# A change to a kernel

A Trainium2 kernel in raw Bass. Each change is traced through the code before it is run; then its result is given, and at the end why.

## The inputs

From the reference program:

~~~python
kernel_name = 'mk_conv_seq_d4_conv_nhwc768_r2_ee526c'
~~~

The reference program's inputs, by name, type and shape:

~~~text
x: float32 [2, 64, 64, 384]
L0_conv_w1: float32 [2, 8, 48, 48]
L0_conv_b1: float32 [2, 8, 48]
L0_conv_w2: float32 [2, 8, 48, 48]
L0_conv_b2: float32 [2, 8, 48]
L1_conv_ln1_g: float32 [384]
L1_conv_ln1_b: float32 [384]
L1_conv_ln2_g: float32 [384]
L1_conv_ln2_b: float32 [384]
L1_conv_w1: float32 [2, 8, 48, 48]
L1_conv_b1: float32 [2, 8, 48]
L1_conv_w2: float32 [2, 8, 48, 48]
L1_conv_b2: float32 [2, 8, 48]
L1_conv_mlp_w1: float32 [384, 1536]
L1_conv_mlp_b1: float32 [1536]
L1_conv_mlp_w2: float32 [1536, 384]
L1_conv_mlp_b2: float32 [384]
L2_conv_w1r: float32 [48, 48]
L2_conv_w1i: float32 [48, 48]
L2_conv_b1: float32 [48, 2]
L2_conv_w2r: float32 [48, 48]
L2_conv_w2i: float32 [48, 48]
L2_conv_b2: float32 [48, 2]
L3_conv_w1: float32 [8, 48, 48, 2]
L3_conv_b1: float32 [8, 48, 2]
L3_conv_w2: float32 [8, 48, 48, 2]
L3_conv_b2: float32 [8, 48, 2]
~~~

## The kernel

This version passes the check below. Parts that the changes do not touch are left out, as marked.

~~~python
from contextlib import ExitStack
import concourse.bass as bass
from concourse import mybir
ALU = mybir.AluOpType
ACT = mybir.ActivationFunctionType
F32 = mybir.dt.float32
F32R = mybir.dt.float32r
P = 128
BATCH, SIDE, CHANNELS = 2, 64, 384
BLOCKS, BLOCK = 8, 48
PAIR = 2 * BLOCK
PAIRS = CHANNELS // PAIR
ROWPAIRS = SIDE * SIDE // P
CHUNK = 4
CHUNKS = ROWPAIRS // CHUNK
HALF = SIDE // 2
HIDDEN = 4 * CHANNELS
KC, HC = CHANNELS // P, HIDDEN // P
TOKENS = 4 * P
TILES = BATCH * SIDE * SIDE // TOKENS
LAG = 2
WPART = 2 * CHANNELS
WPARTS = KC * HIDDEN // WPART
# ... lines 24 to 27 left out
(C_D1, C_ID, C_D2, C_D2A, C_D2B, C_D5, C_D5A, C_D5B, C_D6) = [P * n for n in range(9)]
C_D5P, C_D5P0, C_SIGN = 9 * P, 11 * P, 13 * P
C_COLS = 13 * P + 5
ROWS = PAIR + 1
SECOND, BIAS = ROWS, ROWS + PAIR
W_COLS = BIAS + 1
# ... lines 34 to 40 stand in the diff
        self.index, self.kh = index, kh
        self.forward, self.inverse = forward, inverse
        self.act, self.shrink, self.norm = act, shrink, norm
        if kh == SIDE:
            self.groups = [(0, 1, 1, [(0, SIDE, C_D2A, [0]), (SIDE, SIDE, C_D2B, [0])],
                            [(0, 0, C_D5A, P, 0, True, False), (1, 0, C_D5B, P, 0, False, True)])]
# ... lines 47 to 56 left out
        self.units = index * 2 * PAIRS
# ... lines 58 to 64 left out
def first_of(i):
    return isinstance(i, int) and i == 0
# ... lines 67 to 70 left out
    layers, base = [], 0
    for index, (kh, fwd, inv, act, shrink, norm) in enumerate([
            (SIDE, 1.0, 1.0 / (SIDE * SIDE), ACT.Relu, True, False),
            (HALF, 1.0 / SIDE, 1.0 / SIDE, ACT.Gelu, False, True),
            (SIDE, 1.0 / SIDE, 1.0 / SIDE, ACT.Relu, True, False),
            (SIDE, 1.0 / SIDE, 1.0 / SIDE, ACT.Relu, True, False)]):
# ... lines 77 to 79 left out
def build(nc, x, consts, spectral, ln1, lncol_in, cols, w1, w2, b2, out):
    layers = make_layers()
    with ExitStack() as ctx:
        def sb(name, shape):
            return ctx.enter_context(nc.sbuf_tensor(name, shape, F32))
# ... lines 85 to 88 left out
        after = [nc.dram_tensor(f"after_{n}", (BATCH, SIDE * SIDE, CHANNELS), F32).ap() for n in range(4)]
        layer_in = [x, after[0], after[2], after[3]]
        layer_out = [after[0], after[1], after[3], out]
        UNIT = ROWPAIRS * PAIR
        const = sb("const", [P, C_COLS])
        lnrow = sb("lnrow", [P, 2, CHANNELS])
        lncol = sb("lncol", [P, PAIRS, 2])
        gcol = sb("gcol", [P, 2])
        b2row = sb("b2row", [P, CHANNELS])
        colp = sb("colp", [P, HC + 2 * KC])
        stat = sb("stat", [P, 2, 4, 6])
        mv = sb("mv", [P, BATCH * ROWPAIRS, 2])
        rstd = sb("rstd", [P, BATCH * ROWPAIRS])
        mv2 = sb("mv2", [P, 2, 4, 2])
        rstd2 = sb("rstd2", [P, 2, 4])
        power = sb("power", [P, BATCH * ROWPAIRS])
        eps = sb("eps", [P, BATCH * ROWPAIRS])
        counts = sb("counts", [P, 4])
        w1h, w1l = sbr("w1h", [P, KC * HIDDEN]), sbr("w1l", [P, KC * HIDDEN])
        w2h, w2l = sbr("w2h", [P, KC * HIDDEN]), sbr("w2l", [P, KC * HIDDEN])
# ... lines 109 to 115 stand in the diff
            zs = sb("zs", [P, 2, 4 * PAIR])
            zf = sb("zf", [P, 2, 2, 2 * P])
            h = sb("h", [P, 2, 2, 2 * P])
            clamp = sb("clamp", [P, 4 * PAIR])
            u = sb("u", [P, 2, 2, 2 * PAIR])
            v = sb("v", [P, SIDE, 2, HALF])
            vt = sb("vt", [P, 2, CHUNK * PAIR])
# ... lines 123 to 141 stand in the diff
        F6_BANKS = (M2_BANK, F5_BANK)
        TURN_BANKS, MM1_BANKS, MM2_BANKS = (6, 7), (4, 5), (0, 1, 2, 3)
        s_const, s_wts = sem("s_const"), sem("s_wts")
        x_loaded = [[sem(f"x_loaded{b}{part}") for part in range(HALVES)] for b in range(BATCH)]
        stored = [sem("stored0"), sem("stored1")]
        w_loaded, w_ready = sem("w_loaded"), sem("w_ready")
        f1_done, t_done, f2_done, m1_done = sem("f1_done"), sem("t_done"), sem("f2_done"), sem("m1_done")
# ... lines 149 to 151 left out
        vt_ready, res_ready = sem("vt_ready"), sem("res_ready")
        t2_done, zs_ready = sem("t2_done"), sem("zs_ready")
        gcol_ready, shifted = sem("gcol_ready"), sem("shifted")
        centred, gained, ln_step, sum_ready = sem("centred"), sem("gained"), sem("ln_step"), sem("sum_ready")
        st_done, mv_ready, rs_step, rstd_ready = sem("st_done"), sem("mv_ready"), sem("rs_step"), sem("rstd_ready")
        wpart_loaded, wpart_high, wpart_low = sem("wpart_loaded"), sem("wpart_high"), sem("wpart_low")
        m_loaded = [sem("m_loaded0"), sem("m_loaded1")]
        m_stored = [sem("m_stored0"), sem("m_stored1")]
        st2_done, mv2_ready, rs2_step, rstd2_ready = sem("st2_done"), sem("mv2_ready"), sem("rs2_step"), sem("rstd2_ready")
        xh_ready, skip_ready = sem("xh_ready"), sem("skip_ready")
        turned, mt_ready, mt_high, mt_low = sem("turned"), sem("mt_ready"), sem("mt_high"), sem("mt_low")
        mm1_done, g_ready, g_high, g_low = sem("mm1_done"), sem("g_ready"), sem("g_high"), sem("g_low")
        mm2_done, om_ready = sem("mm2_done"), sem("om_ready")
        def basis(col, width=P):
            return const[:, col:col + width]
        def wpart(first, second, n):
# ... lines 168 to 182 stand in the diff
        @block.sync
        def _(sp):
            sp.dma_start(const[:, :], consts).then_inc(s_const, 16)
            def load_weights(L, i):
                sp.dma_start(wstage[0:ROWS, :, :],
# ... lines 188 to 194 stand in the diff
                    for part in range(HALVES):
                        load_half(L, 0, 0, part)
                    load_weights(L, 0)
                    for part in range(HALVES):
                        load_half(L, 1, 0, part)
                if L.index == 0:
                    split_loads()
                def body(i, last):
                    if not last or following:
# ... lines 204 to 228 stand in the diff
                    m = n % WPARTS
                    if n < WPARTS:
                        src = w1[m // 2 * P:(m // 2 + 1) * P, m % 2 * WPART:(m % 2 + 1) * WPART]
                    else:
# ... lines 233 to 243 stand in the diff
                            sp.dma_start(xm[:, r], tile_view(after[1], 2 * i + (2 + r))).then_inc(m_loaded[r], 16)
# ... lines 245 to 255 stand in the diff
            def f1(L, b, i, k):
                if L.norm:
                    pe.wait_ge(centred, CHUNKS * b + k + 1 + i * (2 * CHUNKS))
                    src = xn
# ... lines 260 to 266 stand in the diff
                    r = CHUNK * k + j
                    mm = pe.matmul(ps[0:PAIR, F1_BANKS[k % 2], j * P:(j + 1) * P],
                                   src[:, r * PAIR:(r + 1) * PAIR], basis(C_D1), start=True, stop=True)
                mm.then_inc(f1_done, 1)
            def post(L, b, i, t, beside):
                base = CHUNKS * (L.units + b)
                if t == 0:
                    pe.wait_ge(v_ready, L.chain + (b + 1) * L.n + i * (2 * L.n))
                    if beside:
                        pe.wait_ge(y_ready, base + 2 * CHUNKS - 1 + i * (2 * CHUNKS))
                if t < CHUNKS:
                    for j in range(CHUNK):
                        r = 2 * (CHUNK * t + j)
                        mm = pe.transpose(ps[:, TT_BANKS[t % 2], j * PAIR:(j + 1) * PAIR],
                                          v[0:PAIR, r:r + 2].rearrange("p a b c -> p (a b c)"),
                                          ident[0:PAIR, 0:PAIR])
                    mm.then_inc(tt_done, 1)
                k = t - 1
                if k >= 0:
                    pe.wait_ge(vt_ready, base + k + 1 + i * (2 * CHUNKS))
                    if k >= 2:
# ... lines 288 to 293 stand in the diff
                if before:
                    post(*before, 0, True)
                for t in range(L.n + STAGES - 1):
                    k = t - 5
                    if 0 <= k < L.n:
# ... lines 299 to 301 left out
                        for half, pos, col, width, to, first, final in L.groups[k][4]:
                            mm = pe.matmul(ps[0:PAIR, F5_BANK, to:to + width],
                                           u[:, k % 2, half, pos * PAIR:(pos + 1) * PAIR],
                                           basis(col, width), start=first, stop=final)
                        mm.then_inc(f5_done, 1)
                    k = t - 4
                    if 0 <= k < L.n:
                        pe.wait_ge(h_ready, 2 * (done + k + 1) + i * (2 * step))
                        if k == 0 and before:
                            pb = before
                            pe.wait_ge(res_ready, CHUNKS * (pb[0].units + pb[1] + 1) + pb[2] * (2 * CHUNKS))
                        npos = L.groups[k][2]
                        to = ps[:, M2_BANK, 0:npos * 2 * PAIR].rearrange("p (a q n c) -> p a q n c", a=2, q=npos, n=2)
                        for pos in range(npos):
                            for n in range(2):
                                mm = pe.matmul(to[:, :, pos, n], h[0:ROWS, k % 2, n, pos * P:(pos + 1) * P],
                                               w[0:ROWS, n, SECOND:BIAS].rearrange("p (a c) -> p a c", a=2),
                                               start=True, stop=True)
                        mm.then_inc(m2_done, 1)
# ... lines 321 to 331 left out
                    if 0 <= k < L.n:
# ... lines 333 to 337 left out
                        mm.then_inc(t2_done, 1)
                    k = t - 1
                    if 0 <= k < L.n:
# ... lines 341 to 343 left out
                        src = z[:, k % 2, :].rearrange("p (s n c) -> p s n c", n=2, c=BLOCK)
                        for ri in range(2):
                            for p0, rows, col, slots in L.groups[k][3]:
                                stop = slots[-1] + 1
                                by = slots[1] - slots[0] if len(slots) > 1 else 1
                                mm = pe.matmul(to[p0:p0 + rows, :, :, ri], basis(col + ri * SIDE, rows),
                                               src[:, slots[0]:stop:by], start=True, stop=True)
                        mm.then_inc(f2_done, 1)
                    k = t
                    if k < L.n:
                        if k == 0:
                            if L.norm:
                                pe.wait_ge(shifted, b + 1 + i * 2)
                            else:
                                pe.wait_ge(y_ready, CHUNKS * (L.units + b + 1) + i * (2 * CHUNKS))
                        s0, slots = L.groups[k][0:2]
                        for j in range(slots):
                            mm = pe.transpose(ps[:, T_BANK, j * PAIR:(j + 1) * PAIR],
                                              y[0:PAIR, s0 + j].rearrange("p a b -> p (a b)"),
                                              ident[0:PAIR, 0:PAIR])
                        mm.then_inc(t_done, 1)
                    if before and t < len(POST_BESIDE):
                        for p in POST_BESIDE[t]:
                            post(*before, p, True)
# ... lines 368 to 377 stand in the diff
                    chain(L, 0, i, before if before[0] else None, (L, 1, i))
                    chain(L, 1, i, (L, 0, i), after if after[0] else None)
                iterate(pe, PAIRS, body)
                if not following:
# ... lines 382 to 396 stand in the diff
                    if n >= 2:
                        pe.wait_ge(g_ready, HC * r + n - 1 + i * (2 * HC))
                    for k in range(KC):
                        at = slice(k * HIDDEN + n * P, k * HIDDEN + (n + 1) * P)
                        for m, (a, b) in enumerate([(w1h, mth), (w1h, mtl), (w1l, mth)]):
                            mm = pe.matmul(ps[:, MM1_BANKS[n % 2], :], a[:, at], b[:, r, k, :],
                                           start=k == 0 and m == 0, stop=k == KC - 1 and m == 2)
                    mm.then_inc(mm1_done, 1)
                def second(r, i, n):
                    pe.wait_ge(g_low, HC * r + n + 1 + i * (2 * HC))
                    if n == 0:
                        wait_past(pe, om_ready, 4 * r + i * 8)
                    at = slice(n * CHANNELS, (n + 1) * CHANNELS)
                    for j in range(4):
                        part = slice(j * P, (j + 1) * P)
                        for m, (a, b) in enumerate([(gh, w2h), (gh, w2l), (gl, w2h)]):
                            mm = pe.matmul(ps[:, MM2_BANKS[j], 0:CHANNELS], a[:, n % 4, part], b[:, at],
                                           start=n == 0 and m == 0, stop=n == HC - 1 and m == 2)
                        if n == HC - 1:
                            mm.then_inc(mm2_done, 1)
                def tile(r, i, following):
                    for t in range(HC + LAG):
                        if t < HC:
                            first(r, i, t)
                        if t == TURN_AT and following:
                            turn(*following)
                        if t >= LAG:
                            second(r, i, t - LAG)
# ... lines 425 to 431 stand in the diff
            token_mlp()
            spectral_layer(layers[2], None, layers[3])
            spectral_layer(layers[3], layers[2], None)
        @block.scalar
        def _(act):
            def f1(L, b, i, k):
                act.wait_ge(f1_done, CHUNKS * (L.units + b) + k + 1 + i * (2 * CHUNKS))
                r = 2 * CHUNK * k
                to = y[0:PAIR].rearrange("p k a r -> p r a k")[:, r:r + 2 * CHUNK]
                src = ps[0:PAIR, F1_BANKS[k % 2], :].rearrange("p (r a k) -> p r a k", a=2, k=HALF)
                if not L.norm:
                    act.activation(to, src, ACT.Copy).then_inc(y_ready, 1)
# ... lines 444 to 446 left out
                act.activation(to, src, ACT.Identity, scale=gcol[0:PAIR, 0:1]).then_inc(y_ready, 1)
                if k == CHUNKS - 1:
                    act.wait_ge(y_ready, CHUNKS * (L.units + b + 1) + i * (2 * CHUNKS))
                    act.activation(y[0:PAIR, 0, 0, :], y[0:PAIR, 0, 0, :], ACT.Identity,
                                   bias=gcol[0:PAIR, 1:2]).then_inc(shifted, 1)
            def post(L, b, i, t):
                if t < CHUNKS:
# ... lines 454 to 459 stand in the diff
                if before:
                    post(*before, 0)
                for t in range(L.n + STAGES - 1):
                    k = t - 5
                    if 0 <= k < L.n:
                        act.wait_ge(f5_done, done + k + 1 + i * step)
                        s0, slots = L.groups[k][0:2]
                        act.activation(v[0:PAIR].rearrange("p r a k -> p k a r")[:, s0:s0 + slots],
                                       ps[0:PAIR, F5_BANK, 0:slots * P].rearrange("p (k a r) -> p k a r", a=2, r=SIDE),
                                       ACT.Copy, scale=L.inverse).then_inc(v_ready, 1)
                    k = t - 3
                    if 0 <= k < L.n:
                        act.wait_ge(m1_done, done + k + 1 + i * step)
                        width = L.groups[k][2] * P
                        for n in range(2):
                            act.activation(h[0:ROWS, k % 2, n, 0:width],
                                           ps[0:ROWS, M1_BANK, n * 2 * P:n * 2 * P + width],
                                           L.act, bias=w[0:ROWS, n, BIAS:W_COLS]).then_inc(h_ready, 1)
                    k = t - 2
                    if 0 <= k < L.n:
                        act.wait_ge(t2_done, done + k + 1 + i * step)
                        width = L.groups[k][2] * P
                        act.activation(zf[0:PAIR, k % 2, :, 0:width],
                                       ps[0:PAIR, T2_BANK, :].rearrange("p (n m) -> p n m", n=2)[:, :, 0:width],
                                       ACT.Copy).then_inc(zf_ready, 1)
                    k = t
                    if k < L.n:
                        act.wait_ge(t_done, done + k + 1 + i * step)
                        n = L.groups[k][1] * PAIR
                        act.activation(z[:, k % 2, 0:n], ps[:, T_BANK, 0:n], ACT.Copy).then_inc(z_ready, 1)
                    if before and t < len(POST_BESIDE):
                        for p in POST_BESIDE[t]:
                            post(*before, p)
# ... lines 493 to 501 stand in the diff
                        f1(L, 0, 0, k)
                def body(i, last):
                    before = (previous, 1, PAIRS - 1) if first_of(i) else (L, 1, i - 1)
                    after = (L, 0, i + 1) if not last else (following, 0, 0)
                    chain(L, 0, i, before if before[0] else None, (L, 1, i))
                    chain(L, 1, i, (L, 0, i), after if after[0] else None)
                iterate(act, PAIRS, body)
                if not following:
# ... lines 510 to 521 stand in the diff
                    act.activation(g[:, n % 2, :], ps[:, MM1_BANKS[n % 2], :], ACT.Gelu,
                                   bias=colp[:, n:n + 1]).then_inc(g_ready, 1)
                    act.wait_ge(g_ready, HC * r + n + 1 + i * (2 * HC))
                    act.activation(gh[:, n % 4, :], g[:, n % 2, :], ACT.Copy).then_inc(g_high, 1)
                def tile(r, i, following):
                    for t in range(HC):
                        first(r, i, t)
                        if t == TURN_AT and following:
                            turn(*following)
# ... lines 531 to 541 stand in the diff
        @block.vector
        def _(dve):
            def chain(L, b, i, before, extra):
                done = L.chain + b * L.n
                step = 2 * L.n
                shrunk = done if L.index == 0 else done - 2 * PAIRS * layers[1].n
                if before:
                    post(*before, 0)
                for t in range(L.n + STAGES - 1):
                    k = t - 4
                    if 0 <= k < L.n:
# ... lines 553 to 558 left out
                        for half in range(2):
                            rows = slice(half * SIDE, (half + 1) * SIDE)
                            for ri in range(2):
                                at = slice(ri * n, (ri + 1) * n)
                                to = u[ri * SIDE:(ri + 1) * SIDE, k % 2, half, 0:n]
                                if L.shrink:
                                    ins = dve.tensor_tensor(to, ps[rows, M2_BANK, at], clamp[rows, at], ALU.subtract)
                                else:
                                    ins = dve.tensor_copy(to, ps[rows, M2_BANK, at])
                        ins.then_inc(u_ready, 1)
                    k = t - 1
                    if 0 <= k < L.n:
                        dve.wait_ge(f2_done, done + k + 1 + i * step)
                        n = L.groups[k][2] * 2 * PAIR
                        dve.tensor_scalar(zs[:, k % 2, 0:n], ps[:, F2_BANK, 0:n],
                                          L.forward, None, ALU.mult).then_inc(zs_ready, 1)
# ... lines 575 to 579 left out
            def split(n):
                dve.wait_ge(wpart_high, n + 1)
                dve.tensor_tensor(wpart(w1l, w2l, n), wraw[:, :], wpart(w1h, w2h, n),
                                  ALU.subtract).then_inc(wpart_low, 1)
            def aggregate(b, part):
                n = ROWPAIRS // HALVES
                dve.wait_ge(st_done, (2 * PAIRS - 1 + b) * ROWPAIRS)
                for r in range(b * ROWPAIRS + part * n, b * ROWPAIRS + (part + 1) * n):
                    dve.bn_aggr(mv[:, r, :], st[:, r].rearrange("p a b -> p (a b)")).then_inc(mv_ready, 1)
            def centre(b, i, k):
                if k % HALF_CHUNKS == 0:
                    dve.wait_ge(x_loaded[b][k // HALF_CHUNKS], 16 * (PAIRS + 1) + i * 16)
                if k == 0:
                    if first_of(i):
                        dve.wait_ge(mv_ready, (b + 1) * ROWPAIRS)
                        dve.wait_ge(rstd_ready, b + 1)
                    if b == 1 or not first_of(i):
                        dve.wait_ge(f1_done, CHUNKS * (layers[1].units + b) + i * (2 * CHUNKS))
# ... lines 598 to 604 stand in the diff
                base = CHUNKS * (L.units + b)
                k = t - 1
                if k == 0:
                    if L.norm:
                        dve.wait_ge(sum_ready, b + 1 + i * 2)
                    else:
                        for part in range(HALVES):
                            dve.wait_ge(x_loaded[b][part], 16 * (PAIRS * L.index + 1) + i * 16)
                    if not (L.index == 0 and first_of(i)):
                        dve.wait_ge(stored[b], 32 * PAIRS * L.index + i * 32)
# ... lines 615 to 627 stand in the diff
                            for n in range(CHUNKS // 2)}
# ... lines 629 to 641 stand in the diff
                    before = (previous, 1, PAIRS - 1) if first_of(i) else (L, 1, i - 1)
                    chain(L, 0, i, before if before[0] else None, first)
                    chain(L, 1, i, (L, 0, i), second)
                iterate(dve, PAIRS, body)
# ... lines 646 to 678 stand in the diff
                        dve.wait_ge(mm2_done, 4 * r + j + 1 + i * 8)
                        dve.tensor_tensor(om[:, r, j, :], ps[:, MM2_BANKS[j], 0:CHANNELS], xm[:, r, j, :],
                                          ALU.add).then_inc(om_ready, 1)
                def tile(r, i, following):
                    for t in range(HC):
                        split_hidden(r, i, t)
                        if following:
                            if t == TURN_AT - 5:
                                statistics(*following)
# ... lines 688 to 701 stand in the diff
            token_mlp()
            spectral_layer(layers[2], None, layers[3])
            spectral_layer(layers[3], layers[2], None)
        @block.gpsimd
        def _(pool):
# ... lines 707 to 713 stand in the diff
                real = C_SIGN + (1 if L.act == ACT.Gelu else 0)
                imag = SECOND + BLOCK
                src, to = wstage[0:ROWS], w[0:ROWS]
                pool.tensor_tensor(to[:, :, 0:BLOCK], src[:, :, 0:BLOCK],
                                   const[0:ROWS, C_SIGN:C_SIGN + 1].unsqueeze(1).to_broadcast([ROWS, 2, BLOCK]),
                                   ALU.mult).then_inc(w_ready, 1)
                pool.tensor_copy(to[:, :, BLOCK:ROWS], src[:, :, BLOCK:ROWS]).then_inc(w_ready, 1)
                pool.tensor_scalar(to[:, :, SECOND:imag], src[:, :, SECOND:imag], const[0:ROWS, real:real + 1], None,
                                   ALU.mult).then_inc(w_ready, 1)
                if L.act == ACT.Gelu:
                    pool.tensor_scalar(to[:, :, imag:BIAS], src[:, :, imag:BIAS],
                                       const[0:ROWS, C_SIGN + 2:C_SIGN + 3], None, ALU.mult).then_inc(w_ready, 1)
                else:
                    pool.tensor_copy(to[:, :, imag:BIAS], src[:, :, imag:BIAS]).then_inc(w_ready, 1)
                pool.tensor_copy(to[:, :, BIAS:], src[:, :, BIAS:]).then_inc(w_ready, 1)
            def norm_columns(i):
                if not first_of(i):
                    pool.wait_ge(shifted, i * 2)
# ... lines 732 to 738 stand in the diff
                shift = lnrow[:, 1:2, bass.ds(i * PAIR, PAIR)].to_broadcast([P, ROWPAIRS, PAIR])
                pool.wait_ge(centred, CHUNKS * (b + 1) + i * (2 * CHUNKS))
                pool.wait_ge(stored[b], 32 * PAIRS + i * 32)
                pool.tensor_tensor(rv, xo, gain, ALU.mult).then_inc(gained, 1)
                pool.wait_ge(gained, b + 1 + i * 2)
                pool.tensor_tensor(xv, xv, rv, ALU.add).then_inc(ln_step, 1)
                pool.wait_ge(ln_step, b + 1 + i * 2)
                pool.tensor_tensor(xv, xv, shift, ALU.add).then_inc(sum_ready, 1)
            def spectral_layer(L, previous, following):
                def body(i, last):
                    if L.norm:
                        gain_and_shift(1, i)
                    if not last:
                        if L.norm:
                            norm_columns(i + 1)
                        weights(L, i + 1)
                        if L.norm:
# ... lines 756 to 767 stand in the diff
            def root(b):
                at = slice(b * ROWPAIRS, (b + 1) * ROWPAIRS)
                pool.wait_ge(mv_ready, (b + 1) * ROWPAIRS)
                pool.tensor_tensor(rstd[:, at], mv[:, at, 1], eps[:, at], ALU.add).then_inc(rs_step, 1)
                pool.wait_ge(rs_step, 3 + b)
                pool.tensor_tensor(rstd[:, at], rstd[:, at], power[:, at], ALU.pow).then_inc(rstd_ready, 1)
            def token_mlp():
                def root2(r, i):
                    pool.wait_ge(mv2_ready, 4 * (r + 1) + i * 8)
                    pool.tensor_tensor(rstd2[:, r, :], mv2[:, r, :, 1], eps[:, 0:4], ALU.add).then_inc(rs2_step, 1)
                    pool.wait_ge(rs2_step, r + 1 + i * 2)
                    pool.tensor_tensor(rstd2[:, r, :], rstd2[:, r, :], power[:, 0:4], ALU.pow).then_inc(rstd2_ready, 1)
                    pool.wait_ge(xh_ready, 4 * (r + 1) + i * 8)
# ... lines 781 to 820 left out
    for row in range(2):
# ... lines 822 to 864 left out
~~~

## The check

Each version is built for the chip and then run in the instruction-level simulator with its race detector on. The run must end, and the outputs must be finite and agree with the reference within bounds. A version can fail by a data race, a semaphore race, a deadlock, NaN or inf, wrong values, a read of memory that it has not written, or a refusal by the build. The simulator fills memory that was never written with NaN and refuses most reads of bytes that still belong to an earlier tile.

## Change 1, to the kernel above

~~~diff
--- before.py
+++ after.py
@@ -34,7 +34,7 @@
 HALVES = 2
 HALF_CHUNKS = CHUNKS // HALVES
 STAGES = 6
-POST_BESIDE = ((1, 2), (3, 4), (5, 6), (7, 8))
+POST_BESIDE = ((1, 2, 3), (4, 5), (6, 7), (8,))
 F1_BESIDE = ((0,), (1,), (2, 3), (4, 5), (6, 7))
 class Layer:
     def __init__(self, index, kh, forward, inverse, act, shrink, norm, chain_base):
@@ -109,7 +109,10 @@
         with ExitStack() as scope:
             def sb(name, shape):
                 return scope.enter_context(nc.sbuf_tensor(name, shape, F32))
-            xs = sb("xs", [P, 2, UNIT])
+            with nc.sbuf_tensor("wraw", [P, WPART], F32) as wraw:
+                pass
+            xn = sb("xn", [P, UNIT])
+            xs1 = sb("xs1", [P, UNIT])
             res = sb("res", [P, 2, UNIT])
             y = sb("y", [P, HALF, 2, SIDE])
             z = sb("z", [P, 2, 4 * PAIR])
@@ -123,19 +126,18 @@
             wstage = sb("wstage", [P, 2, W_COLS])
             w = sb("w", [P, 2, W_COLS])
             st = sb("st", [P, BATCH * ROWPAIRS, PAIRS, 6])
-            with nc.sbuf_tensor("wraw", [P, WPART], F32) as wraw:
-                pass
-            xn = sb("xn", [P, UNIT])
+            xs = (sb("xs0", [P, UNIT]), xs1)
         with ExitStack() as scope:
             def sb(name, shape, dtype=F32):
                 return scope.enter_context(nc.sbuf_tensor(name, shape, dtype))
             xm = sb("xm", [P, 2, 4, CHANNELS])
+            g = sb("g", [P, 2, TOKENS])
+            gl = sb("gl", [P, 4, TOKENS], F32R)
             xh = sb("xh", [P, 2, 4, CHANNELS])
             om = sb("om", [P, 2, 4, CHANNELS])
             mt = sb("mt", [P, KC, TOKENS])
             mth, mtl = sb("mth", [P, 2, KC, TOKENS], F32R), sb("mtl", [P, 2, KC, TOKENS], F32R)
-            g = sb("g", [P, 2, TOKENS])
-            gh, gl = sb("gh", [P, 4, TOKENS], F32R), sb("gl", [P, 4, TOKENS], F32R)
+            gh = sb("gh", [P, 4, TOKENS], F32R)
         ps = ctx.enter_context(nc.psum_tensor("ps", [P, 8, 512], F32))
         T_BANK, F2_BANK, T2_BANK, M1_BANK, M2_BANK, F5_BANK = range(6)
         F1_BANKS = TT_BANKS = (6, 7)
@@ -168,15 +170,16 @@
             m = n % WPARTS
             return (first if n < WPARTS else second)[:, m * WPART:(m + 1) * WPART]
         ident = basis(C_ID)
+        SPLIT_AT = 2
         TURN_AT = 8
         def unit_view(a, b, i):
             return a[b].rearrange("(r p) c -> p r c", p=P)[:, :, bass.ds(i * PAIR, PAIR)]
         def half_view(a, b, i, part):
             n = ROWPAIRS // HALVES
             return unit_view(a, b, i)[:, part * n:(part + 1) * n]
-        def half_buffer(t, b, part):
+        def half_buffer(t, part):
             n = UNIT // HALVES
-            return t[:, b, part * n:(part + 1) * n].rearrange("p (r c) -> p r c", c=PAIR)
+            return t[:, part * n:(part + 1) * n].rearrange("p (r c) -> p r c", c=PAIR)
         def tile_view(a, n):
             return a.rearrange("b (n j p) c -> p (b n) j c", p=P, j=4)[:, bass.ds(n, 1)].rearrange("p o j c -> p (o j) c")
         block = ctx.enter_context(nc.Block())
@@ -188,7 +191,7 @@
                              spectral[L.index].rearrange("(g k) p n -> p g k n", k=2)[:, bass.ds(i, 1)]
                              .rearrange("p o k n -> p (o k) n")).then_inc(w_loaded, 16)
             def load_half(L, b, i, part):
-                sp.dma_start(half_buffer(xs, b, part),
+                sp.dma_start(half_buffer(xs[b], part),
                              half_view(layer_in[L.index], b, i, part)).then_inc(x_loaded[b][part], 16)
             def spectral_layer(L, loaded, following):
                 if not loaded:
@@ -204,25 +207,23 @@
                         sp.wait_ge(w_ready, 5 * (PAIRS * L.index + 1) + i * 5)
                         load_weights(following if last else L, 0 if last else i + 1)
                     for b in range(BATCH):
+                        if L.index == 1 and last and b == 1:
+                            sp.wait_ge(stored[0], 32 * PAIRS * (L.index + 1))
+                            sp.wait_ge(gained, 2 * PAIRS)
+                            sp.wait_ge(f1_done, CHUNKS * layers[2].units)
+                            for r in range(2):
+                                sp.dma_start(xm[:, r], tile_view(after[1], r)).then_inc(m_loaded[r], 16)
                         for part in range(HALVES):
                             sp.wait_ge(res_ready, CHUNKS * (L.units + b) + HALF_CHUNKS * (part + 1) + i * (2 * CHUNKS))
                             sp.dma_start(half_view(layer_out[L.index], b, i, part),
-                                         half_buffer(res, b, part)).then_inc(stored[b], 16)
+                                         half_buffer(res[:, b], part)).then_inc(stored[b], 16)
                             if not last:
                                 load_half(L, b, i + 1, part)
                             elif following:
                                 sp.wait_ge(stored[b], 32 * (PAIRS * L.index + 1))
                                 load_half(following, b, 0, part)
                 iterate(sp, PAIRS, body)
-                if not following:
-                    for b in range(BATCH):
-                        sp.wait_ge(stored[b], 32 * PAIRS * (L.index + 1))
             def split_loads():
-                sp.dma_start(lnrow[:, :, :], ln1.rearrange("a c -> (a c)").partition_broadcast(P)
-                             .rearrange("p (a c) -> p a c", a=2)).then_inc(s_wts, 16)
-                sp.dma_start(lncol[0:PAIR, :, :], lncol_in).then_inc(s_wts, 16)
-                sp.dma_start(b2row[:, :], b2.partition_broadcast(P)).then_inc(s_wts, 16)
-                sp.dma_start(colp[:, :], cols).then_inc(s_wts, 16)
                 for n in range(2 * WPARTS):
                     if n:
                         sp.wait_ge(wpart_low, n)
@@ -233,11 +234,21 @@
                         src = w2[2 * m * P:2 * (m + 1) * P, :].rearrange("(k p) n -> p k n", p=P)
                     dst = wraw[:, :] if n < WPARTS else wraw[:, :].rearrange("p (k n) -> p k n", k=2)
                     sp.dma_start(dst, src).then_inc(wpart_loaded, 16)
+                sp.dma_start(lnrow[:, :, :], ln1.rearrange("a c -> (a c)").partition_broadcast(P)
+                             .rearrange("p (a c) -> p a c", a=2)).then_inc(s_wts, 16)
+                sp.dma_start(lncol[0:PAIR, :, :], lncol_in).then_inc(s_wts, 16)
+                sp.dma_start(b2row[:, :], b2.partition_broadcast(P)).then_inc(s_wts, 16)
+                sp.dma_start(colp[:, :], cols).then_inc(s_wts, 16)
             def token_mlp_moves():
-                for r in range(2):
-                    sp.dma_start(xm[:, r], tile_view(after[1], r)).then_inc(m_loaded[r], 16)
+                sp.wait_ge(stored[1], 32 * PAIRS * 2)
                 def body(i, last):
                     for r in range(2):
+                        if last and r == 1:
+                            for n in range(2):
+                                sp.wait_ge(m_stored[n], 16 * TILES // (2 * BATCH))
+                            for part in range(HALVES):
+                                load_half(layers[2], 0, 0, part)
+                            load_weights(layers[2], 0)
                         sp.wait_ge(om_ready, 4 * (r + 1) + i * 8)
                         sp.dma_start(tile_view(after[2], 2 * i + r), om[:, r]).then_inc(m_stored[r], 16)
                         if not last:
@@ -245,11 +256,15 @@
                 iterate(sp, TILES // 2, body)
                 for r in range(2):
                     sp.wait_ge(m_stored[r], 16 * TILES // 2)
+                for part in range(HALVES):
+                    load_half(layers[2], 1, 0, part)
             spectral_layer(layers[0], False, layers[1])
             spectral_layer(layers[1], True, None)
             token_mlp_moves()
-            spectral_layer(layers[2], False, layers[3])
+            spectral_layer(layers[2], True, layers[3])
             spectral_layer(layers[3], True, None)
+            for b in range(BATCH):
+                sp.wait_ge(stored[b], 32 * PAIRS * 4)
         @block.tensor
         def _(pe):
             pe.wait_ge(s_const, 16)
@@ -260,7 +275,7 @@
                 else:
                     if k % HALF_CHUNKS == 0:
                         pe.wait_ge(x_loaded[b][k // HALF_CHUNKS], 16 * (PAIRS * L.index + 1) + i * 16)
-                    src = xs[:, b]
+                    src = xs[b]
                 if k >= 2:
                     pe.wait_ge(y_ready, CHUNKS * (L.units + b) + k - 1 + i * (2 * CHUNKS))
                 for j in range(CHUNK):
@@ -288,6 +303,15 @@
                         pe.wait_ge(res_ready, base + k - 1 + i * (2 * CHUNKS))
                     pe.matmul(ps[:, F6_BANKS[k % 2], 0:CHUNK * PAIR], basis(C_D6), vt[:, k % 2, :],
                               start=True, stop=True).then_inc(f6_done, 1)
+            def turn(r, i):
+                pe.wait_ge(xh_ready, 4 * (r + 1) + i * 8)
+                for k in range(KC):
+                    if k >= 2:
+                        pe.wait_ge(mt_ready, KC * r + k - 1 + i * (2 * KC))
+                    for j in range(4):
+                        mm = pe.transpose(ps[:, TURN_BANKS[k % 2], j * P:(j + 1) * P],
+                                          xh[:, r, j, k * P:(k + 1) * P], ident)
+                    mm.then_inc(turned, 1)
             def chain(L, b, i, before, after):
                 done = L.chain + b * L.n
                 step = 2 * L.n
@@ -368,10 +392,14 @@
                     if after and t >= L.n:
                         for p in F1_BESIDE[t - L.n]:
                             f1(*after, p)
+                    if L.norm and not after and t == L.n + 1:
+                        turn(0, 0)
             def spectral_layer(L, previous, following):
                 if not previous:
                     for k in range(CHUNKS):
                         f1(L, 0, 0, k)
+                    if L.index > 0:
+                        pe.wait_ge(om_ready, 4 * TILES)
                 def body(i, last):
                     before = (previous, 1, PAIRS - 1) if first_of(i) else (L, 1, i - 1)
                     after = (L, 0, i + 1) if not last else (following, 0, 0)
@@ -382,15 +410,6 @@
                     for t in range(CHUNKS + 1):
                         post(L, 1, PAIRS - 1, t, False)
             def token_mlp():
-                def turn(r, i):
-                    pe.wait_ge(xh_ready, 4 * (r + 1) + i * 8)
-                    for k in range(KC):
-                        if k >= 2:
-                            pe.wait_ge(mt_ready, KC * r + k - 1 + i * (2 * KC))
-                        for j in range(4):
-                            mm = pe.transpose(ps[:, TURN_BANKS[k % 2], j * P:(j + 1) * P],
-                                              xh[:, r, j, k * P:(k + 1) * P], ident)
-                        mm.then_inc(turned, 1)
                 def first(r, i, n):
                     if n == 0:
                         pe.wait_ge(mt_low, KC * (r + 1) + i * (2 * KC))
@@ -425,7 +444,7 @@
                 def body(i, last):
                     tile(0, i, (1, i))
                     tile(1, i, None if last else (0, i + 1))
-                turn(0, 0)
+                pe.wait_ge(res_ready, CHUNKS * layers[2].units)
                 iterate(pe, TILES // 2, body)
             spectral_layer(layers[0], None, layers[1])
             spectral_layer(layers[1], layers[0], None)
@@ -454,6 +473,12 @@
                     act.wait_ge(tt_done, CHUNKS * (L.units + b) + t + 1 + i * (2 * CHUNKS))
                     act.activation(vt[:, t % 2, :], ps[:, TT_BANKS[t % 2], 0:CHUNK * PAIR],
                                    ACT.Copy).then_inc(vt_ready, 1)
+            def turn(r, i):
+                for k in range(KC):
+                    act.wait_ge(turned, KC * r + k + 1 + i * (2 * KC))
+                    act.activation(mt[:, k, :], ps[:, TURN_BANKS[k % 2], :], ACT.Identity,
+                                   scale=colp[:, HC + k:HC + k + 1],
+                                   bias=colp[:, HC + KC + k:HC + KC + k + 1]).then_inc(mt_ready, 1)
             def chain(L, b, i, before, after):
                 done = L.chain + b * L.n
                 step = 2 * L.n
@@ -493,9 +518,12 @@
                     if after and t >= L.n:
                         for p in F1_BESIDE[t - L.n]:
                             f1(*after, p)
-                    if L.index == 0 and b == 0 and first_of(i) and t < 2 * WPARTS:
-                        act.wait_ge(wpart_loaded, 16 * (t + 1))
-                        act.activation(wpart(w1h, w2h, t), wraw[:, :], ACT.Copy).then_inc(wpart_high, 1)
+                    if L.norm and not after and t == L.n + 1:
+                        act.wait_ge(s_wts, 64)
+                        turn(0, 0)
+                    if L.index == 0 and b == 0 and first_of(i) and 0 <= t - SPLIT_AT < 2 * WPARTS:
+                        act.wait_ge(wpart_loaded, 16 * (t - SPLIT_AT + 1))
+                        act.activation(wpart(w1h, w2h, t - SPLIT_AT), wraw[:, :], ACT.Copy).then_inc(wpart_high, 1)
             def spectral_layer(L, previous, following):
                 if not previous:
                     for k in range(CHUNKS):
@@ -510,12 +538,6 @@
                     for t in range(CHUNKS + 1):
                         post(L, 1, PAIRS - 1, t)
             def token_mlp():
-                def turn(r, i):
-                    for k in range(KC):
-                        act.wait_ge(turned, KC * r + k + 1 + i * (2 * KC))
-                        act.activation(mt[:, k, :], ps[:, TURN_BANKS[k % 2], :], ACT.Identity,
-                                       scale=colp[:, HC + k:HC + k + 1],
-                                       bias=colp[:, HC + KC + k:HC + KC + k + 1]).then_inc(mt_ready, 1)
                 def first(r, i, n):
                     act.wait_ge(mm1_done, HC * r + n + 1 + i * (2 * HC))
                     wait_past(act, g_low, HC * r + n - 1 + i * (2 * HC))
@@ -531,11 +553,10 @@
                 def body(i, last):
                     tile(0, i, (1, i))
                     tile(1, i, None if last else (0, i + 1))
-                turn(0, 0)
+                act.wait_ge(res_ready, CHUNKS * layers[2].units)
                 iterate(act, TILES // 2, body)
             spectral_layer(layers[0], None, layers[1])
             spectral_layer(layers[1], layers[0], None)
-            act.wait_ge(s_wts, 64)
             token_mlp()
             spectral_layer(layers[2], None, layers[3])
             spectral_layer(layers[3], layers[2], None)
@@ -598,7 +619,7 @@
                         dve.wait_ge(gained, b + i * 2)
                 for r in range(k * CHUNK, (k + 1) * CHUNK):
                     at, row = slice(r * PAIR, (r + 1) * PAIR), b * ROWPAIRS + r
-                    ins = dve.tensor_scalar(xn[:, at], xs[:, b, at], mv[:, row, 0:1], rstd[:, row:row + 1],
+                    ins = dve.tensor_scalar(xn[:, at], xs[b][:, at], mv[:, row, 0:1], rstd[:, row:row + 1],
                                             ALU.subtract, ALU.mult)
                 ins.then_inc(centred, 1)
             def post(L, b, i, t):
@@ -615,13 +636,33 @@
                 if k >= 0:
                     dve.wait_ge(f6_done, base + k + 1 + i * (2 * CHUNKS))
                     at = slice(k * CHUNK * PAIR, (k + 1) * CHUNK * PAIR)
-                    dve.tensor_tensor(res[:, b, at], ps[:, F6_BANKS[k % 2], 0:CHUNK * PAIR], xs[:, b, at],
+                    dve.tensor_tensor(res[:, b, at], ps[:, F6_BANKS[k % 2], 0:CHUNK * PAIR], xs[b][:, at],
                                       ALU.add).then_inc(res_ready, 1)
                     if L.index == 0:
                         dve.wait_ge(res_ready, base + k + 1 + i * (2 * CHUNKS))
                         for r in range(k * CHUNK, (k + 1) * CHUNK):
                             dve.bn_stats(st[:, b * ROWPAIRS + r, i if isinstance(i, int) else bass.ds(i, 1), :],
                                          res[:, b, r * PAIR:(r + 1) * PAIR]).then_inc(st_done, 1)
+            def statistics(r, i):
+                dve.wait_ge(m_loaded[r], 16 + i * 16)
+                for j in range(4):
+                    dve.bn_stats(stat[:, r, j, :], xm[:, r, j, :]).then_inc(st2_done, 1)
+                dve.wait_ge(st2_done, 4 * (r + 1) + i * 8)
+                dve.tensor_copy(counts[:, :], stat[:, r, :, 0])
+                for j in range(4):
+                    dve.bn_aggr(mv2[:, r, j, :], stat[:, r, j, :]).then_inc(mv2_ready, 1)
+            def normalise(r, i):
+                dve.wait_ge(mv2_ready, 4 * (r + 1) + i * 8)
+                dve.wait_ge(rstd2_ready, r + 1 + i * 2)
+                for j in range(4):
+                    dve.tensor_scalar(xh[:, r, j, :], xm[:, r, j, :], mv2[:, r, j, 0:1], rstd2[:, r, j:j + 1],
+                                      ALU.subtract, ALU.mult).then_inc(xh_ready, 1)
+            def split_input(r, i, k):
+                dve.wait_ge(mt_ready, KC * r + k + 1 + i * (2 * KC))
+                dve.tensor_copy(mth[:, r, k, :], mt[:, k, :]).then_inc(mt_high, 1)
+                dve.wait_ge(mt_high, KC * r + k + 1 + i * (2 * KC))
+                dve.tensor_tensor(mtl[:, r, k, :], mt[:, k, :], mth[:, r, k, :],
+                                  ALU.subtract).then_inc(mt_low, 1)
             def spectral_layer(L, previous, following):
                 def centre_steps(b, i):
                     return {L.n - 2 + n: [lambda n=n: (centre(b, i, 2 * n), centre(b, i, 2 * n + 1))]
@@ -629,13 +670,15 @@
                 def body(i, last):
                     first, second = {}, {}
                     if L.index == 0 and first_of(i):
-                        first = {t: [lambda t=t: split(t)] for t in range(2 * WPARTS)}
+                        first = {SPLIT_AT + t: [lambda t=t: split(t)] for t in range(2 * WPARTS)}
                     if L.norm:
                         first = centre_steps(1, i)
                         if first_of(i):
                             first.update({4 + part: [lambda part=part: aggregate(1, part)] for part in range(HALVES)})
                         if not last:
                             second = centre_steps(0, i + 1)
+                        else:
+                            second = {L.n - 2: [lambda: statistics(0, 0)], L.n: [lambda: normalise(0, 0)]}
                     if L.index == 0 and last:
                         second = centre_steps(0, 0)
                         second.update({4 + part: [lambda part=part: aggregate(0, part)] for part in range(HALVES)})
@@ -646,33 +689,16 @@
                 if not following:
                     for t in range(CHUNKS + 1):
                         post(L, 1, PAIRS - 1, t)
+                        if L.norm and t < KC:
+                            split_input(0, 0, t)
             def token_mlp():
-                def statistics(r, i):
-                    dve.wait_ge(m_loaded[r], 16 + i * 16)
-                    for j in range(4):
-                        dve.bn_stats(stat[:, r, j, :], xm[:, r, j, :]).then_inc(st2_done, 1)
-                    dve.wait_ge(st2_done, 4 * (r + 1) + i * 8)
-                    dve.tensor_copy(counts[:, :], stat[:, r, :, 0])
-                    for j in range(4):
-                        dve.bn_aggr(mv2[:, r, j, :], stat[:, r, j, :]).then_inc(mv2_ready, 1)
-                def normalise(r, i):
-                    dve.wait_ge(mv2_ready, 4 * (r + 1) + i * 8)
-                    dve.wait_ge(rstd2_ready, r + 1 + i * 2)
-                    for j in range(4):
-                        dve.tensor_scalar(xh[:, r, j, :], xm[:, r, j, :], mv2[:, r, j, 0:1], rstd2[:, r, j:j + 1],
-                                          ALU.subtract, ALU.mult).then_inc(xh_ready, 1)
-                def split_input(r, i):
-                    for k in range(KC):
-                        dve.wait_ge(mt_ready, KC * r + k + 1 + i * (2 * KC))
-                        dve.tensor_copy(mth[:, r, k, :], mt[:, k, :]).then_inc(mt_high, 1)
-                        dve.wait_ge(mt_high, KC * r + k + 1 + i * (2 * KC))
-                        dve.tensor_tensor(mtl[:, r, k, :], mt[:, k, :], mth[:, r, k, :],
-                                          ALU.subtract).then_inc(mt_low, 1)
                 def split_hidden(r, i, n):
                     dve.wait_ge(g_high, HC * r + n + 1 + i * (2 * HC))
                     dve.tensor_tensor(gl[:, n % 4, :], g[:, n % 2, :], gh[:, n % 4, :],
                                       ALU.subtract).then_inc(g_low, 1)
                 def results(r, i):
+                    if r == 0 and first_of(i):
+                        dve.wait_ge(stored[1], 32 * PAIRS * 2)
                     dve.wait_ge(skip_ready, r + 1 + i * 2)
                     wait_past(dve, m_stored[r], i * 16)
                     for j in range(4):
@@ -688,14 +714,12 @@
                             if t == TURN_AT - 3:
                                 normalise(*following)
                             if t == TURN_AT:
-                                split_input(*following)
+                                for k in range(KC):
+                                    split_input(*following, k)
                     results(r, i)
                 def body(i, last):
                     tile(0, i, (1, i))
                     tile(1, i, None if last else (0, i + 1))
-                statistics(0, 0)
-                normalise(0, 0)
-                split_input(0, 0)
                 iterate(dve, TILES // 2, body)
             spectral_layer(layers[0], None, layers[1])
             spectral_layer(layers[1], layers[0], None)
@@ -707,7 +731,6 @@
             pool.memset(power[:, :], -0.5).then_inc(rs_step, 1)
             pool.memset(eps[:, :], LN_EPS).then_inc(rs_step, 1)
             pool.wait_ge(s_const, 16)
-            pool.wait_ge(s_wts, 64)
             def weights(L, i):
                 pool.wait_ge(w_loaded, 16 * (PAIRS * L.index + 1) + i * 16)
                 wait_past(pool, m2_done, L.chain + i * (2 * L.n))
@@ -732,7 +755,7 @@
                 pool.tensor_tensor(gcol[0:PAIR, :], lncol[0:PAIR, bass.ds(i, 1), :].rearrange("p o a -> p (o a)"),
                                    const[0:PAIR, C_SIGN + 3:C_SIGN + 5], ALU.mult).then_inc(gcol_ready, 1)
             def gain_and_shift(b, i):
-                xv = xs[:, b, :].rearrange("p (r c) -> p r c", c=PAIR)
+                xv = xs[b][:, :].rearrange("p (r c) -> p r c", c=PAIR)
                 xo = xn[:, :].rearrange("p (r c) -> p r c", c=PAIR)
                 rv = res[:, b, :].rearrange("p (r c) -> p r c", c=PAIR)
                 gain = lnrow[:, 0:1, bass.ds(i * PAIR, PAIR)].to_broadcast([P, ROWPAIRS, PAIR])
@@ -756,12 +779,13 @@
                             gain_and_shift(0, i + 1)
                     elif following:
                         if following.norm:
+                            pool.wait_ge(s_wts, 64)
                             norm_columns(0)
                             root(0)
                         weights(following, 0)
                         if following.norm:
+                            root(1)
                             gain_and_shift(0, 0)
-                            root(1)
                 if not previous:
                     weights(L, 0)
                 iterate(pool, PAIRS, body)
~~~

### Trace

**Step 1. The hunks, in order.**
- `POST_BESIDE` regroups posts 1..8 over t=0..3.
- `wraw`, `xn` and `xs1` go to the front of scope one and `xs0` to its end. `xs` becomes a tuple.
- Scope two becomes xm, g, gl, xh, om, mt, mth, mtl, gh.
- `SPLIT_AT = 2`. `half_buffer` loses `b`.
- SP: the xm loads move into layer 1's last trip. The final `stored` waits move. The `s_wts` loads follow the weight parts. Layer 2's first loads move into the MLP.
- PE, ACT and DVE: the first tile's `turn`, `statistics`, `normalise` and `split_input` move into layer 1. New waits are on `om_ready`, `res_ready`, `stored[1]` and `s_wts`.
- Pool: the `s_wts` wait moves, and `root(1)` comes before `gain_and_shift(0, 0)`.

**Step 2. Layout, in floats per partition.** UNIT = 32*96 = 3072.
- Scope one: xn 0–3072, xs1 –6144, res –12288, y –16384, z –17152, zs –17920, zf –18944, h –19968, clamp –20352, u –21120, v –25216, vt –25984, wstage and w to about 26760, st to about 28296, xs0 to about 31368. The total is the old one, since only the order changed.
- Scope two: xm 0–3072 (xn), g and gl 3072–6144 (xs1), xh –9216 (res[0]), om –12288 (res[1]), mt –13824 (y), mth –16896 (y, z), mtl –19968 (z to h), gh –22016 (clamp, u, head of v).
- So xs0, wstage, w and vt are under nothing in scope two.

**Step 3. Regrouped posts.** Can post 3 at t=0 block? On PE it waits for `res_ready` of chunk 0, which comes from DVE's post 1. That needs F6 of chunk 0, from PE's post 1, besides DVE's own waits at k=0 (`sum_ready` or `x_loaded`, and `stored`), which this change leaves as they were. ACT's `vt` slot 1 is rewritten after `tt_done` of t=3, and PE issued F6 of chunk 1 before those transposes. Bank 7 held F1 chunk 7, but stage T at t=0 waits for the full `y_ready` or `shifted` before post 1. Post 8 still falls at t=3, before M2 at t=4, which waits for all of `res_ready`. This closes.

**Step 4. SPLIT_AT.** WPARTS = 6, so the parts need t=2..13. The chain runs `range(L.n + 5)`. Is L.n at least 9? The first group has one slot, `z` holds at most 4 slots per group, and v needs 32, so L.n >= 1 + ceil(31/4) = 9 and t reaches 13. SP sits in `split_loads` until `wpart_low` is 11, but both batches' xs loads and the first weights were issued earlier, so the chain can advance. `s_wts` then reaches 64. Pool no longer waits for it at the start, and its `weights` reads only `const` and `wstage`. Its first use of lnrow or lncol follows `pool.wait_ge(s_wts, 64)`. xn overlies wraw, and its first write is `centre(0, 0, ...)` in layer 0's last trip, after every split.

**Step 5. root(1) before the gain.** Does Pool wait for something that needs the gain? `root(1)` needs `mv_ready` 64, from `aggregate(1, part)` at t=4,5 of layer 1's first chain. Those need layer 0's last posts at t<4. `norm_columns(0)` and `weights` precede `root(1)`, so that chain can start. `centre(1, 0, 0)` wants `gained` 1 at t=L.n-2; at most 4 slots per group gives L.n >= 8, so this is at 6 or later, after both aggregates. `rs_step` goes 2, 3, 4, matching `3 + b`. No cycle.

**Step 6. Early xm load.** Tiles 0 and 1 lie in batch 0. `stored[0]` reaches 128 after layer 0 and 256 after layer 1's last b=0 stores, which are already issued. xm overwrites xn: its readers are F1 (`f1_done` 8*16 = 128, all of layers 0 and 1) and Pool's gain (`gained` 8, one per batch per trip). `gain_and_shift(1, 3)` needs `stored[1]` 128+96 = 224, met by trip 2. None of these depends on the b=1 store behind them.

**Step 7. statistics and normalise.** They run at t=L.n-2 and t=L.n of `chain(L, 1, 3)`. xh replaces res[0]; its store is complete, since `m_loaded[0]` follows `stored[0]` 256. Pool's reads of res[0] precede `sum_ready`, which DVE's posts awaited. `rstd2` comes from Pool's `root2`. The order of Pool's calls past its printed lines is left out, but it did not change.

**Step 8. turn(0, 0) at t=L.n+1.** `not after` holds only for b=1 of the last trip. PE waits for xh, which DVE makes one t earlier. For k=2 it waits for `mt_ready` 1; ACT reaches its turn after inputs that PE issued before its own turn. Banks 6 and 7 were drained: the last posts waited for all `vt_ready`, and F1 was waited for through `shifted`. mt overlies y, whose last transposes were at t=L.n-1; `turned` follows them, and the Trainium skill (TensorE page) says MATMULs complete in program order.

Then `post(..., 0, False)` writes bank 6 with no `mt_ready` wait. Could ACT still be reading turn k=2? Post 0 waits for the full `v_ready`, whose last increments come from ACT at t=L.n+2..L.n+4, after the turn. The PSUM page calls ScalarE's queue strict FIFO, so those reads are over.

**Step 9. split_input(0, 0, t) between the last posts.** mth[0] lies at 13824–15360, in y only. mtl[0] lies at 16896–18432, over z, zs and zf. DVE's u step waited for the last `m2_done`, behind PE's f2, t2 and m1. v and vt, used by the remaining posts, are untouched.

**Step 10. MLP entry.** ACT's first g write overlies xs1, which DVE's posts read; `res_ready` 128 closes it. The same wait on PE frees F6's banks 4 and 5 for MM1 and the low banks for MM2. gh over v follows too. om over res[1] is guarded by `stored[1]` 256 in `results`, for r=0 of trip 0. SP waits for the same value before later tile loads. `turn(1, 0)` rewrites mt after PE's first matmul waited for `mt_low` 3.

**Step 11. Early layer 2 loads.** There are 16 tiles; batch 0 is tiles 0..7, four per r, so 64, which equals 16*16/4. Could partial counts of later stores meet it? `results` waits for `m_stored[r]` at i*16 before writing om, so each store is issued after its predecessor landed; at i=7 the counts are already at least 112 and 96. xs0 and wstage are free of MLP data. The last wstage read ended before the M1 matmuls of layer 1's last trip, hence before `stored`.

**Step 12. Layer 2 start.** F1 uses banks 6 and 7, drained since PE waited for `mt_low`. y overlies mt and mth: `f1_done` follows the matmuls that read mth, and those waited for `mt_low`, which follows DVE's reads of mt. Banks 0–5 wait for `om_ready` 4*16 = 64, the exact total. res[1] overlies om: DVE's post for b=1 waits for `x_loaded[1]`, issued after all `m_stored`. `w_loaded` is 144 and `x_loaded` 144, as expected. The closing waits are 32*4*4 = 512 per batch.

**Step 13. Weighing.** Every moved block kept its waits or received a stronger one. The riskiest new access is the turn in banks 6 and 7 just before the final posts, closed by `pe.wait_ge(v_ready, ...)` with ACT's order. Next is xm over xn, closed by `sp.wait_ge(gained, 2 * PAIRS)` and the `f1_done` wait. What remains uncertain is the unseen Pool code. The forecast is a pass.

Verdict before the run: it passes the check (chance of passing: 86 in 100).

### Result

The version passed the check.

## Why change 1 passed

A near version failed with a data race:

~~~text
RaceCondition: Single-core race (core 0)
WRITE(xm) without proper synchronization with prior op READ(xn) which is Pool instruction #77, but this WRITE is only synchronized with Pool instructions through #76. The current op is SDMA packets on HWDGE queue of SP (qSPDynamicHW) engines 0,1,2,3,4,5,6,7,8,9,10,11,12,13,14,15 (#87 on engine 0).
Prior Instruction I-18936 :  PL TensorTensor wait:S[stored1]>=224 out=[dt.float32@res_set+3072:[[6144, 128], [1, 3072]]] in=[dt.float32@xn_set:[[3072, 128], [1, 3072]], dt.float32@lnrow_set+288:[[768, 128], [0, 32], [1, 96]]] op=AluOpType.mult  update:S[gained]++1
[cut]
~~~

From that version to this one:

~~~diff
--- before.py
+++ after.py
@@ -210,4 +210,6 @@
                         if L.index == 1 and last and b == 1:
                             sp.wait_ge(stored[0], 32 * PAIRS * (L.index + 1))
+                            sp.wait_ge(gained, 2 * PAIRS)
+                            sp.wait_ge(f1_done, CHUNKS * layers[2].units)
                             for r in range(2):
                                 sp.dma_start(xm[:, r], tile_view(after[1], r)).then_inc(m_loaded[r], 16)
@@ -397,4 +399,6 @@
                     for k in range(CHUNKS):
                         f1(L, 0, 0, k)
+                    if L.index > 0:
+                        pe.wait_ge(om_ready, 4 * TILES)
                 def body(i, last):
                     before = (previous, 1, PAIRS - 1) if first_of(i) else (L, 1, i - 1)
@@ -441,4 +445,5 @@
                     tile(0, i, (1, i))
                     tile(1, i, None if last else (0, i + 1))
+                pe.wait_ge(res_ready, CHUNKS * layers[2].units)
                 iterate(pe, TILES // 2, body)
             spectral_layer(layers[0], None, layers[1])
~~~

The tightest place is the early `xm` load. `xm` lies on `xn` (both floats 0–3072), and SP starts the load inside layer 1's last trip, before the b=1 stores. `stored[0]` at 32*4*2 = 256 proves that batch 0 is finished, not that batch 1's gain is. `gain_and_shift(1, 3)` on Pool still reads `xn` for batch 1.

The near version had that wait alone. Its message names `WRITE(xm)` against Pool #77, a TensorTensor that reads `xn_set`, waits for `stored1` at 224 (32*4 + 3*32) and increments `gained`. That is `pool.tensor_tensor(rv, xo, gain, ALU.mult).then_inc(gained, 1)` for b=1, i=3. The load was ordered only through #76.

`sp.wait_ge(gained, 2 * PAIRS)` waits for 8, the increment of that last gain, so the read has completed. The rule comes from the code and the message: overwriting what another engine reads needs a wait reached only after the last reader.

`sp.wait_ge(f1_done, CHUNKS * layers[2].units)` (8*16 = 128) covers the other reader of `xn`, PE's F1. The other added waits guard PSUM banks at the MLP's entry and at layer 2's start. The message names neither PE nor PSUM, so what each prevents alone is not run.

On a chip. No chip run of this version is shown, and a pass in the simulator leaves that open.

The trace in hindsight. Step 6 decided it: it named both readers of `xn` and closed them with `gained` 8 and `f1_done` 128, and the near run confirms the first. Steps 10 and 12 rightly cite the other added waits (`res_ready` 128, `om_ready` 64). The layout sums of step 2 recount correctly as plain sizes. One sentence of step 13 is false: "Every moved block kept its waits or received a stronger one." Layer 2's first batch 0 loads came after both `m_stored` at 128 and now wait for 64, as step 11 says, and the `xm` load gave up `stored[1]` at 256 for `gained` 8 and `f1_done` 128; those waits are weaker, and they suffice only because they count the last users of the bytes involved. Step 7 rests on left-out Pool calls around `root2`, as it says, and step 9 on DVE's wait for `m2_done`, which stands in left-out lines without a note; the pass settles both for the simulator.

To carry over. When a load is moved earlier into a buffer that overlies another, list every reader of the old buffer on each engine and both batches, and check that a wait counts the last one; a store count of one batch need not cover the other batch's last reader.
